# A change to a kernel

A Trainium2 kernel in raw Bass. Each change is traced through the code before it is run; then its result is given, and at the end why.

## The inputs

The reference program's inputs, by name, type and shape:

~~~text
x: float32 [32, 128, 128]
cond_256: float32 [32, 32]
cond_64: float32 [32, 64]
L0_cond_input_basis: float32 [32, 128]
L0_cond_mode_to_rank: float32 [32, 64]
L0_cond_output_basis: float32 [64, 128]
L0_attn_W_q: float32 [128, 128]
L0_attn_W_k: float32 [128, 128]
L0_attn_W_v: float32 [128, 128]
L0_attn_W_o: float32 [128, 128]
L0_attn_gn_weight: float32 [128]
L0_attn_gn_bias: float32 [128]
L0_cond2_rms_w: float32 [128]
L0_cond2_wg_W: float32 [128, 8]
L0_cond2_wg_b: float32 [8]
L0_cond2_gg_W: float32 [32, 8]
L0_cond2_gg_b: float32 [8]
L0_cond2_W1: float32 [8, 128, 256]
L0_cond2_b1: float32 [8, 256]
L0_cond2_W2: float32 [8, 256, 256]
L0_cond2_b2: float32 [8, 256]
L0_cond2_W3: float32 [8, 256, 128]
L0_cond2_b3: float32 [8, 128]
L0_ffn_w_gate: float32 [8, 128]
L0_ffn_W1: float32 [8, 128, 512]
L0_ffn_b1: float32 [8, 512]
L0_ffn_W2: float32 [8, 512, 128]
L0_ffn_b2: float32 [8, 128]
L1_cond_Wqkv: float32 [384, 128]
L1_cond_bqkv: float32 [384]
L1_cond_Wout: float32 [128, 128]
L1_cond_bout: float32 [128]
L1_cond_Wc1: float32 [128, 160]
L1_cond_bc1: float32 [128]
L1_cond_Wc2: float32 [16, 128]
L1_cond_bc2: float32 [16]
L1_cond_We1: float32 [128, 32]
L1_cond_be1: float32 [128]
L1_cond_We2: float32 [128, 128]
L1_cond_be2: float32 [128]
L1_cond_ln_g: float32 [128]
L1_cond_ln_b: float32 [128]
L1_attn_Wq: float32 [128, 1024]
L1_attn_Wk: float32 [128, 1024]
L1_attn_Wv: float32 [128, 1024]
L1_attn_Wb: float32 [128, 8]
L1_attn_Wa: float32 [128, 8]
L1_attn_A_log: float32 [8]
L1_attn_dt_bias: float32 [8]
L1_attn_Wg: float32 [128, 1024]
L1_attn_o_norm_w: float32 [128]
L1_attn_Wo: float32 [1024, 128]
L1_attn_W_fc: float32 [128, 512]
L1_attn_W_proj: float32 [512, 128]
L1_cond2_q_right: float32 [4, 32]
L1_cond2_spectral_gate: float32 [1, 1, 1, 32]
L1_ffn_W_in: float32 [128, 512]
L1_ffn_b_in: float32 [512]
L1_ffn_W_out: float32 [512, 128]
L1_ffn_b_out: float32 [128]
~~~

## The kernel

This version passes the check below. Parts that the changes do not touch are left out, as marked.

~~~python
from contextlib import ExitStack
import concourse.bass as bass
import numpy as np
from concourse import mybir
B = 32
T = 128
D = 128
GB = 4
GROUPS = B // GB
GT = GB * T
NE = 8
HALVES = 2
# ... lines 13 to 20 left out
AX = mybir.AxisListType
class Chain:
    def __init__(self, eng, sem):
        self.eng, self.sem, self.base, self.n = eng, sem, 0, 0
    def turn(self, it, per_turn, before=0):
        self.base, self.n = it * per_turn + before, 0
    def link(self, ins):
        ins.then_inc(self.sem, 1)
        self.n += 1
        self.eng.wait_ge(self.sem, self.base + self.n)
class Memory:
# ... lines 32 to 37 left out
    def sb(self, name, shape, dt=F32):
        return self.ctx.enter_context(self.nc.sbuf_tensor(f"{self.stage}_{name}", shape, dt))
    def ps(self, name, shape, dt=F32):
        return self.ctx.enter_context(self.nc.psum_tensor(f"{self.stage}_{name}", shape, dt))
    def sem(self, name):
        self.sems.append(self.nc.alloc_semaphore(f"{self.stage}_{name}"))
        return self.sems[-1]
# ... lines 45 to 47 left out
SLOTS = 256
TILES = 2 * B * T // SLOTS + NE - 1
# ... lines 50 to 53 left out
def router(m):
# ... lines 55 to 64 left out
    for s in ("logits", "shifted", "exp", "picked", "counted", "placed", "rows_kept"):
        g[s] = m.sem("gate_" + s)
    g["scattered"] = [m.sem(f"scattered{i}") for i in range(PR)]
# ... lines 68 to 75 left out
def gate_shift(nc, ch, g):
    ch.link(nc.vector.tensor_reduce(g["mx"][:], g["lg"][:], AX.X, ALU.max))
    nc.vector.tensor_tensor(g["lg"][:], g["lg"][:], over_experts(g["mx"][:]),
                            ALU.subtract).then_inc(g["shifted"], 1)
# ... lines 80 to 82 left out
def gate_pick(nc, dve, ch, g, c, n):
# ... lines 84 to 86 left out
        last = nc.vector.max(g["t8"][:, b, :], c["e"][:, n * GB + b, :])
# ... lines 88 to 91 left out
        last = nc.vector.match_replace(g["rest"][:, b, :], g["t8"][:, b, :], c["e"][:, n * GB + b, :], 2.0)
    ch.link(last)
    nc.vector.tensor_scalar(g["kept"][:].rearrange("p e b -> p b e"), g["rest"][:, :, 0:NE], 1.5, None, ALU.is_ge).then_inc(g["picked"], 1)
def gate_count(nc, pe, g, w, n, out):
    pe.wait_ge(g["picked"], n + 1)
# ... lines 97 to 99 left out
    nc.tensor.matmul(out[:, 0:NE * GB], w["ones"][:], by_pair, start=True, stop=True)
    nc.tensor.matmul(out[:, NE * GB:2 * NE * GB], w["below"][:], by_pair, start=True, stop=True).then_inc(g["counted"], 1)
def gate_place(nc, dve, ch, g, c, n, counts):
# ... lines 103 to 108 left out
    dve.wait_ge(g["picked"], n + 1)
# ... lines 110 to 131 left out
def tile_tables(nc, ch, g, w, c):
    shape = [128, TILES, NE]
# ... lines 134 to 136 left out
    ch.link(nc.vector.tensor_tensor(g["over"][:], g["cnt"][:].unsqueeze(2).to_broadcast([128, NE, 16]),
                                    w["steps"][:].unsqueeze(1).to_broadcast([128, NE, 16]), ALU.is_gt))
# ... lines 139 to 141 left out
    ch.link(nc.vector.tensor_tensor(g["first"][:], g["ends"][:], g["tiles"][:], ALU.subtract))
# ... lines 143 to 162 left out
    ch.link(nc.vector.tensor_tensor(c["no_token"][:], w["spare"][:], c["no_token"][:], ALU.subtract))
def pair_weights(nc, ch, c, one, total):
    by_block = lambda ap: ap.rearrange("p e b -> p b e")
    ex = c["e"][:, :, 0:NE]
    ch.link(nc.vector.tensor_reduce(total[:], ex, AX.X, ALU.add))
    ch.link(nc.vector.reciprocal(total[:], total[:]))
    for k in range(2):
        ch.link(nc.vector.tensor_tensor(by_block(one[:]), by_block(c["pos"][:]), c["place"][:, k, :].unsqueeze(2).to_broadcast([128, B, NE]), ALU.is_equal))
        ch.link(nc.vector.tensor_tensor(by_block(one[:]), by_block(one[:]), ex, ALU.mult))
        ch.link(nc.vector.tensor_reduce(c["weight"][:, k, :], by_block(one[:]), AX.X, ALU.add))
    ch.link(nc.vector.tensor_tensor(c["weight"][:], c["weight"][:], total[:].unsqueeze(1).to_broadcast([128, 2, B]), ALU.mult))
def mixing_basis(nc, w, c, dram, start_loads):
# ... lines 175 to 282 stand in the diff
    EPS_GN, EPS_RMS = 1e-5, 1e-6
    with ExitStack() as ctx:
        m = Memory(nc, ctx, "ret")
        xT = c["x1T"]
        proj = m.sb("proj", [K, GT])
        hid = m.sb("hid", [R, GT])
# ... lines 289 to 291 left out
        vm = m.sb("vm", [128, 2, GB, HQ * (D + 8)])
# ... lines 293 to 296 left out
        spread = m.sb("spread", [128, GB])
        gmean = m.sb("gmean", [128, GB])
        scale = m.sb("scale", [128, GB])
# ... lines 300 to 307 left out
        g = router(m)
        s_ps = [m.ps(f"sp{i}", [128, HQ, T]) for i in range(HQ)]
        y_ps = [m.ps(f"yp{i}", [128, GT]) for i in range(2)]
# ... lines 311 to 317 stand in the diff
             "primed", "proj_made", "proj_kept", "hid_made", "hid_kept", "q_made", "q_kept", "k_made", "k_kept",
             "v_made", "v_kept", "qm_made", "s_made", "p_made", "raw_kept", "p3_made", "y_made", "means", "mean_made", "spreads",
             "var_made", "affine", "yn_kept", "o_made", "x1_kept", "sq_kept", "turned", "gn_var", "gn_root", "gate_seen", "late_seen", "rms_var", "rms_root",
             "chain", "pool_chain"))
        HD = HQ - 1
        def of_cond(ap, u):
            return ap[:, of_group(u)].unsqueeze(2)
        def own_heads(rows):
            return rows.rearrange("p (k x) -> p k x", k=HQ)[:, :, 0:D].rearrange("p k (q y) -> p k q y", q=HQ)[:, :, :, 0:8]
# ... lines 327 to 334 stand in the diff
                ch = Chain(pool, pool_chain)
                def mask(u, b):
                    pool.wait_ge(raw_kept, u * GB + b + 2)
# ... lines 338 to 340 left out
                def norm_root(n):
                    pool.wait_ge(gn_var, n + 1)
                    nc.gpsimd.tensor_tensor(scale[:], scale[:], minus_half[:], ALU.pow).then_inc(gn_root, 1)
# ... lines 344 to 349 stand in the diff
                    if u < GROUPS:
                        mask(u, 0)
                    if 0 <= r < GROUPS:
# ... lines 353 to 366 left out
            def _(pe):
                def project_1(v):
                    pe.wait_ge(x_in[v], 16)
# ... lines 370 to 373 left out
                    nc.tensor.matmul(xa[0:K, :], w["ibT"][:], xT[:, v, :], start=True, stop=True).then_inc(proj_made, 1)
                def project_2(v):
                    pe.wait_ge(proj_kept, v + 1)
                    nc.tensor.matmul(xa[0:R, :], c["mtr"][:], proj[:], start=True, stop=True).then_inc(hid_made, 1)
                def project_q(v):
                    pe.wait_ge(hid_kept, v + 1)
                    nc.tensor.matmul(xa[:], c["obw"][:, 0:D], hid[:], start=True, stop=True).then_inc(q_made, 1)
                def project_k(v, h):
                    if v >= 2:
                        pe.wait_ge(yn_kept, v - 1)
                    nc.tensor.matmul(y_ps[h][:], c["obw"][:, D:2 * D], hid[:], start=True, stop=True).then_inc(k_made, 1)
# ... lines 385 to 387 left out
                        last = nc.tensor.matmul(xa[:, b * T:(b + 1) * T], hid[:, b * T:(b + 1) * T], c["obw"][:, 2 * D:3 * D],
                                                start=True, stop=True)
                    last.then_inc(v_made, 1)
                def scores(u, half, b):
# ... lines 392 to 396 left out
                    for i in range(HQ):
                        rows = slice(i * 32, (i + 1) * 32)
# ... lines 399 to 416 left out
                def norm_var(n):
                    pe.wait_ge(spreads, n + 1)
                    nc.tensor.matmul(tb[:, 8:8 + GB], w["by8"][:], spread[:], start=True, stop=True).then_inc(var_made, 1)
# ... lines 420 to 425 left out
                        last = nc.tensor.transpose(tb[:, b * T:(b + 1) * T], xT[:, n, b * T:(b + 1) * T], w["ident"][:])
# ... lines 427 to 433 left out
                        last = nc.tensor.matmul(xa[:, b * NE:(b + 1) * NE], xT[:, m, b * T:(b + 1) * T], c["wg1"][:], start=True, stop=True)
# ... lines 435 to 483 left out
            def _(act):
# ... lines 485 to 494 left out
                def keep_raw(u, b):
                    act.wait_ge(s_made, u * GB * HQ + b * HQ + HQ)
                    nc.scalar.copy(pT[:, b % 2, HD * HQ:, :], s_ps[HD][:]).then_inc(raw_kept, 1)
                def norm(n, h):
                    act.wait_ge(affine, n + 1)
                    for b in range(GB):
                        last = nc.scalar.activation(yn[:, b * T:(b + 1) * T], y_ps[h][:, b * T:(b + 1) * T], ACT.Identity,
                                                    bias=shift[:, b:b + 1], scale=scale[:, b:b + 1])
                    last.then_inc(yn_kept, 1)
                def keep_rows(n):
# ... lines 505 to 515 left out
                    nc.scalar.copy(g["pairs"][:, n % PR, :, :, D], w["pair"][:, of_group(n), :]).then_inc(g["rows_kept"], 1)
                act.sem_inc(raw_kept, 1)
                act.wait_ge(primed, 2)
# ... lines 519 to 541 left out
            def _(dve):
                ch = Chain(dve, chain)
                def keep_proj(v):
                    dve.wait_ge(proj_made, v + 1)
                    nc.vector.tensor_tensor(proj[:].rearrange("p (b t) -> p b t", t=T), xa[0:K, :].rearrange("p (b t) -> p b t", t=T),
                                            of_cond(w["condTp"], v).to_broadcast([K, GB, T]), ALU.mult).then_inc(proj_kept, 1)
                def keep_hid(v):
                    dve.wait_ge(hid_made, v + 1)
                    nc.vector.tensor_tensor(hid[:].rearrange("p (b t) -> p b t", t=T), xa[0:R, :].rearrange("p (b t) -> p b t", t=T),
                                            of_cond(w["rankTp"], v).to_broadcast([R, GB, T]), ALU.mult).then_inc(hid_kept, 1)
# ... lines 552 to 577 left out
                def norm_spread(u):
# ... lines 579 to 582 left out
                    nc.vector.tensor_tensor(spread[:], dev[:], mv[:, :, 1], ALU.add).then_inc(spreads, 1)
                def norm_affine(u):
                    dve.wait_ge(var_made, u + 1)
                    nc.vector.tensor_scalar(scale[:], tb[:, 8:8 + GB], EPS_GN, None, ALU.add).then_inc(gn_var, 1)
# ... lines 587 to 591 left out
                def residual(n):
                    dve.wait_ge(o_made, n + 1)
                    nc.vector.tensor_tensor(xT[:, n, :], tb[:], xT[:, n, :], ALU.add).then_inc(x1_kept, 1)
# ... lines 595 to 605 left out
                def gate_norm(n):
                    dve.wait_ge(rms_root, n + 1)
                    dve.wait_ge(gate_seen, n + 1)
                    ch.link(nc.vector.tensor_tensor(g["lg"][:], seen[:, 0:GB * NE].rearrange("p (b e) -> p b e", e=NE), over_experts(rms[:]), ALU.mult))
# ... lines 610 to 617 stand in the diff
                keep_q(0)
                keep_k(0, 0)
                decay(0, 0)
                for u in range(GROUPS + 2):
# ... lines 622 to 674 left out
        nc.gpsimd.indirect_dma_start(results, bass.IndirectOffsetOnAxis(ap=aim[:, t % AR, j:j + 1], axis=0),
                                     y[:, t % YS, j, :], None).then_inc(stored[t % YS], 16)
# ... lines 677 to 679 left out
def tiles_first(nc, m, w, c, dram, E2, loaded_2):
# ... lines 681 to 687 left out
    xT = m.sb("xT", [128, 2, SLOTS])
# ... lines 689 to 695 left out
    gathered = [m.sem(f"gathered{i}") for i in range(XR)]
    stored = [m.sem(f"stored{i}") for i in range(YS)]
    aimed, chain = m.sem("aimed"), m.sem("chain")
    turned, x_kept, staged, h1_made, h1_kept, h2_made, h2_kept, y_made, y_kept = (
        m.sem(s) for s in ("turned", "x_kept", "staged", "h1_made", "h1_kept", "h2_made", "h2_kept", "y_made", "y_kept"))
# ... lines 701 to 714 left out
    def tensor(pe):
        def turn(t):
            pe.wait_ge(gathered[t % XR], 16 * (t // XR + 1))
            if t >= 2:
                pe.wait_ge(x_kept, t - 1)
            for j in range(2):
                last = nc.tensor.transpose(xT_ps[t % 2][:, j * 128:(j + 1) * 128], xg[:, t % XR, j, 0:D], w["ident"][:])
            last.then_inc(turned, 1)
        def first_layer(t):
# ... lines 724 to 727 left out
            for i in range(HT):
                nc.tensor.matmul(h1_ps[t % 2][:, i, :], W1(t, i), xT[:, t % 2, :], start=True, stop=True).then_inc(h1_made, 1)
# ... lines 730 to 755 left out
    def scalar(act):
        def first_layer(t):
            if t >= 2:
                act.wait_ge(h2_made, HT * (t - 1))
            for i in range(HT):
                act.wait_ge(h1_made, HT * (t + 1))
                nc.scalar.activation(h1[:, t % 2, i, :], h1_ps[t % 2][:, i, :], ACT.Relu, bias=b1(t, i)).then_inc(h1_kept, 1)
        def second_layer(t):
            if t >= 2:
                act.wait_ge(y_made, t - 1)
            for i in range(HT):
                act.wait_ge(h2_made, HT * (t + 1))
                nc.scalar.activation(h2[:, t % 2, i, :], h2_ps[t % 2][:, i, :], ACT.Relu, bias=b2(t, i)).then_inc(h2_kept, 1)
# ... lines 769 to 773 left out
    def vector(dve):
        ch = Chain(dve, chain)
        def stage_weights(t):
# ... lines 777 to 779 left out
            nc.vector.tensor_copy(wt[:, t % WR, :], w["E1"][:, bass.ds(e, 1), :].squeeze(1)).then_inc(staged, 1)
        def keep_x(t):
# ... lines 782 to 784 left out
            nc.vector.tensor_copy(xT[:, t % 2, :], xT_ps[t % 2][:, 0:SLOTS]).then_inc(x_kept, 1)
# ... lines 786 to 811 left out
def field_basis(nc, m, w, c, dram, banks):
# ... lines 813 to 827 left out
    first, r_kept, fp_made, var, root, normed, turned, turn_kept, logits, peak, exps, fa, stored, chain = (
        m.sem("f_" + s) for s in ("first", "r_kept", "fp_made", "var", "root", "normed", "turned", "turn_kept",
# ... lines 830 to 834 left out
    def tensor(pe):
        nc.tensor.matmul(c1_ps[:], w["Wc1cT"][:], w["condT"][:], start=True, stop=True)
        nc.tensor.matmul(r_ps[:], w["We1T"][:], w["condT"][:], start=True, stop=True).then_inc(first, 1)
        pe.wait_ge(r_kept, 1)
        nc.tensor.matmul(fp_ps[:], r[:], w["We2T"][:], start=True, stop=False)
        nc.tensor.matmul(fp_ps[:], w["ones"][0:1, 0:B], w["be2"][:], start=False, stop=True).then_inc(fp_made, 1)
        pe.wait_ge(normed, 1)
        nc.tensor.transpose(fpT_ps[:], fp[:], w["ident"][0:B, 0:B]).then_inc(turned, 1)
        pe.wait_ge(turn_kept, 1)
        nc.tensor.matmul(fa_ps[:], fpT[:], w["peT"][:], start=True, stop=True).then_inc(logits, 1)
    def scalar(act):
        nc.scalar.activation(c["expA"][:], w["Alog"][:], ACT.Exp)
        act.wait_ge(var, 1)
        nc.scalar.activation(rstd[:], rstd[:], ACT.Sqrt).then_inc(root, 1)
        act.wait_ge(peak, 1)
        nc.scalar.activation(e[:], fa_ps[:], ACT.Exp, bias=mx[:], accum_out=z[:]).then_inc(exps, 1)
    def vector(dve):
        ch = Chain(dve, chain)
# ... lines 853 to 886 left out
def combine_first(nc, m, w, c, dram, loaded_2, banks, stored, YS):
# ... lines 888 to 895 left out
    weighed, mixed, turned, m_kept, lg_kept, chain = (m.sem("mix_" + s) for s in ("weighed", "mixed", "turned", "m_kept", "lg_kept", "chain"))
# ... lines 897 to 908 left out
    def tensor(pe):
        def turn(u):
            pe.wait_ge(mixed, u + 1)
            if u >= 2:
                pe.wait_ge(m_kept, u - 1)
            for b in range(GB):
                last = nc.tensor.transpose(turn_ps[u % 2][:, b * T:(b + 1) * T], g["pairs"][:, u % PR, b, 0, 0:D], w["ident"][:])
            last.then_inc(turned, 1)
# ... lines 917 to 952 left out
        ch = Chain(dve, chain)
# ... lines 954 to 1003 left out
def tiles_second(nc, m, w, c, dram):
# ... lines 1005 to 1011 left out
    xT = m.sb("xT", [128, 2, SLOTS])
# ... lines 1013 to 1019 left out
    aimed, chain = m.sem("aimed"), m.sem("chain")
    turned, x_kept, staged, h_made, h_kept, y_made, y_kept = (
        m.sem(s) for s in ("turned", "x_kept", "staged", "h_made", "h_kept", "y_made", "y_kept"))
# ... lines 1023 to 1033 left out
    def tensor(pe):
        def turn(t):
            pe.wait_ge(gathered[t % XR], 16 * (t // XR + 1))
            if t >= 2:
                pe.wait_ge(x_kept, t - 1)
            for j in range(2):
                last = nc.tensor.transpose(xT_ps[t % 2][:, j * 128:(j + 1) * 128], xg[:, t % XR, j, 0:D], w["ident"][:])
            last.then_inc(turned, 1)
# ... lines 1042 to 1073 left out
        ch = Chain(dve, chain)
# ... lines 1075 to 1107 left out
def combine_second(nc, m, w, c, dram, turn_ps, stored, YS):
    YR = 3
    yt = m.sb("yt", [128, YR, GB, 2, D])
    rows = m.sb("rows", [128, 2, GB, D])
# ... lines 1112 to 1115 left out
    weighed, mixed, turned, x_kept, padded, primed = (m.sem("mix_" + s) for s in ("weighed", "mixed", "turned", "x_kept", "padded", "primed"))
# ... lines 1117 to 1137 left out
                last = nc.tensor.transpose(turn_ps[u % 2][:, b * T:(b + 1) * T], rows[:, u % 2, b, :], w["ident"][:])
# ... lines 1139 to 1148 left out
            nc.vector.tensor_tensor(x2T[:, u % 2, :], turn_ps[u % 2], c["x1T"][:, u, :], ALU.add).then_inc(x_kept, 1)
# ... lines 1150 to 1181 left out
def field_attention(nc, w, c, dram):
    NH, HQ, GH = 16, 4, 8
    SCALE = HEAD_DIM ** -0.5
    EPS = 1e-6
    with ExitStack() as ctx:
        m = Memory(nc, ctx, "field")
        xT = m.sb("xT", [128, 2, GT])
        qT = m.sb("qT", [128, 2, GT])
# ... lines 1190 to 1192 left out
        vm = m.sb("vm", [128, 2, GB, HQ * (D + 8)])
# ... lines 1194 to 1217 left out
        raw = m.sb("raw", [128, GB, 2 * GH])
# ... lines 1219 to 1229 left out
        x_in = [m.sem(f"x_in{i}") for i in range(2)]
# ... lines 1231 to 1239 left out
        with nc.Block() as block:
# ... lines 1241 to 1275 left out
            def _(pool):
# ... lines 1277 to 1307 left out
                def root(u):
# ... lines 1309 to 1311 left out
                    nc.gpsimd.tensor_tensor(dg[:], w["ident"][:].unsqueeze(1).to_broadcast([128, GB, T]),
                                            r[:].unsqueeze(2).to_broadcast([128, GB, T]), ALU.mult).then_inc(s["dg_made"], 1)
# ... lines 1314 to 1339 left out
            def _(pe):
# ... lines 1341 to 1360 left out
                def scores(n, half, b, pair, group):
# ... lines 1362 to 1366 left out
                    for i in (2 * pair, 2 * pair + 1):
                        rows = slice(i * 32, (i + 1) * 32)
                        nc.tensor.matmul(s_ps[i][:], qT[rows, half, b * T:(b + 1) * T], km[rows, half, :, b * T:(b + 1) * T],
                                         start=True, stop=True).then_inc(s["s_made"], 1)
                def turn(n, slot, i):
                    pe.wait_ge(s["exps"], n * HQ + i + 1 + EXPS0)
                    pe.wait_ge(s["pt_kept"], n * HQ + i - 1 + TURNED0)
                    for k in range(HQ):
                        last = nc.tensor.transpose(pt_ps[i % 2][:, k, :], p[:, slot, i * HQ + k, :], w["ident"][:])
                    last.then_inc(s["turned"], 1)
# ... lines 1377 to 1387 left out
                        last = nc.tensor.transpose(xa[:, b * T:(b + 1) * T], fe[:, h, b, :, :].rearrange("p h d -> p (h d)"), w["ident"][:])
# ... lines 1389 to 1402 left out
                    nc.tensor.matmul(xa[:], w["ones"][:], dg[:].rearrange("p b t -> p (b t)"), start=True, stop=True).then_inc(s["rt_made"], 1)
# ... lines 1404 to 1408 left out
                        last = nc.tensor.transpose(bank[0:GB * GH, at:at + T], al[:, g, :, :].rearrange("p b h -> p (b h)"), w["ident"][:])
# ... lines 1410 to 1544 left out
            def _(dve):
# ... lines 1546 to 1628 left out
                before = ch.n
                LINKS = 2
# ... lines 1631 to 1673 left out
def delta_rule(nc, w, dram, x3, late, start_late, late_in):
    H, HH = 8, 4
    BL, NB = 32, 4
    AHEAD = RING = 8
# ... lines 1678 to 1687 left out
    with ExitStack() as ctx:
# ... lines 1689 to 1711 left out
        prod = m.sb("prod", [128, BL * BL // 4])
# ... lines 1713 to 1729 left out
        n_ps = m.ps("np", [128, GT])
# ... lines 1731 to 1765 left out
        with nc.Block() as block:
# ... lines 1767 to 1887 left out
            def _(pe):
# ... lines 1889 to 1893 left out
                def project_kq(p, units):
                    for u in units:
# ... lines 1896 to 1900 left out
                        ps = x_ps[h // HH][:, h % HH, :]
# ... lines 1902 to 1970 left out
                        last = nc.tensor.transpose(w_ps[:, j, :], og[:, h, :], w["ident"][:])
# ... lines 1972 to 2008 left out
                def step(t, k):
                    r, q, p, before, g = Row(t, k), Row(t, k + AHEAD), Row(t, k + AHEAD + 1), Row(t, k - 1), group_of(t, k)
# ... lines 2011 to 2082 left out
            def _(act):
# ... lines 2084 to 2136 left out
                def step(t, k):
                    r, p, before, g = Row(t, k), Row(t, k + AHEAD + 1), Row(t, k - 1), group_of(t, k)
# ... lines 2139 to 2180 left out
            def _(pool):
                ch = Chain(pool, s["inverting"])
                def inverses(p, lanes=slice(0, 128), late=None):
# ... lines 2184 to 2191 left out
                    own = dd[lanes, :, :]
                    ch.link(nc.gpsimd.tensor_tensor(own, ll[lanes, :, :].rearrange("p j i -> p i j"), minus[lanes, :].unsqueeze(2).to_broadcast([n, BL, BL]), ALU.mult))
                    ch.link(nc.gpsimd.tensor_tensor(own.rearrange("p i j -> p (i j)")[:, 0:BL * BL:BL + 1], w["ones"][lanes, 0:BL], w["ones"][lanes, 0:BL], ALU.mult))
# ... lines 2195 to 2220 left out
                before = ch.n
# ... lines 2222 to 2234 left out
            def _(dve):
# ... lines 2236 to 2262 left out
                def solve(r, wave):
# ... lines 2264 to 2266 left out
                    for pair, g in pieces(wave):
                        rows, two, at = slice(g * BL, (g + 1) * BL), slice(2 * pair, 2 * pair + 2), slice(2 * pair % HH, 2 * pair % HH + 2)
# ... lines 2269 to 2343 left out
                def step(t, k):
                    r, q, before, g = Row(t, k), Row(t, k + AHEAD), Row(t, k - 1), group_of(t, k)
# ... lines 2346 to 2380 left out
                ch.link(nc.vector.tensor_copy(eye[:], w["ident"][:].unsqueeze(1).to_broadcast([128, H, T])))
                nc.vector.tensor_scalar(w["dWo"][:], w["dWo"][:], w["onw"][:], None, ALU.mult).then_inc(s["folded"], 1)
# ... lines 2383 to 2392 left out
                before = ch.n
# ... lines 2394 to 2396 left out
def last_layer(nc, w, dram, x3):
# ... lines 2398 to 2401 left out
    with ExitStack() as ctx:
# ... lines 2403 to 2424 left out
        out_stored = [m.sem(f"out_stored{i}") for i in range(2)]
# ... lines 2426 to 2428 left out
        s = {n: m.sem(n) for n in names}
        pieces = lambda g: 2 if g == 0 else 1
        before = lambda g: sum(pieces(i) for i in range(g))
        def parts(g, first):
            return [slice(first + i * 2 // pieces(g), first + (i + 1) * 2 // pieces(g)) for i in range(pieces(g))]
        with nc.Block() as block:
            @block.sync
            def _(sp):
                sp.dma_start(xp[:], dram["xpT"][GROUPS, :, :]).then_inc(s["x_in"], 16)
                sp.dma_start(xs[:], dram["x2T"][GROUPS, :, :]).then_inc(s["x_in"], 16)
# ... lines 2439 to 2444 left out
            def _(pe):
# ... lines 2446 to 2451 left out
                def spread(k):
                    pe.wait_ge(s["peak_made"], k + 1)
                    nc.tensor.matmul(s_ps[0:1, 0:128], peak[:], w["ident"][:], start=True, stop=True).then_inc(s["peak_turned"], 1)
                    pe.wait_ge(s["one_made"], k + 1)
                    nc.tensor.matmul(s_ps[:, 128:129], w["ones"][0:1, :], one[:], start=True, stop=True).then_inc(s["one_spread"], 1)
# ... lines 2457 to 2463 left out
                def output(g):
                    if g > 1:
                        pe.wait_ge(s["o_kept"], g - 1)
                    for i in range(pieces(g)):
                        for high in range(2):
                            pe.wait_ge(s["t_high" if high else "t_low"], before(g) + i + 1)
                            for j in range(*parts(g, 2 * high)[i].indices(HT)):
                                first, final = i == 0 and high == 0 and j == 0, j == HT - 1
# ... lines 2472 to 2475 left out
                pe.wait_ge(s["x_in"], 32)
# ... lines 2477 to 2496 left out
            def _(act):
                def keep_xr(g):
                    act.wait_ge(s["xr_made"], g + 1)
                    nc.scalar.copy(xr[:, g, :], turn_ps[g % 2][:]).then_inc(s["xr_kept"], 1)
# ... lines 2501 to 2505 left out
                def round_low(g):
                    for i, part in enumerate(parts(g, 0)):
                        act.wait_ge(s["t_low_made"], before(g) + i + 1)
                        nc.scalar.activation(f2[:, g % 3, part, :], f2[:, g % 3, part, :], ACT.Identity, bias=shift[:]).then_inc(s["t_low"], 1)
                keep_xr(0)
                act.wait_ge(s["x_in"], 32)
# ... lines 2512 to 2522 left out
                act.wait_ge(s["scaled"], 1)
# ... lines 2524 to 2528 left out
            def _(pool):
                def round_high(g):
                    for i, part in enumerate(parts(g, 2)):
                        pool.wait_ge(s["t_high_made"], before(g) + i + 1)
                        nc.gpsimd.tensor_tensor(f2[:, g % 3, part, :], f2[:, g % 3, part, :],
                                                shift[:].unsqueeze(2).to_broadcast([128, part.stop - part.start, GT]), ALU.add).then_inc(s["t_high"], 1)
                pool.wait_ge(s["x_in"], 32)
# ... lines 2536 to 2548 left out
            def _(dve):
                ch = Chain(dve, s["chain"])
                def peak_of_xr(g):
                    dve.wait_ge(s["xr_kept"], g + 1)
                    nc.vector.tensor_reduce(am[:, g:g + 1], xr[:, g, :], AX.X, ALU.max, apply_absolute_value=True).then_inc(s["am_made"], 1)
                def scale(k):
# ... lines 2555 to 2558 left out
                    nc.vector.tensor_reduce(one[:], s_ps[0:1, 0:128], AX.X, ALU.max).then_inc(s["one_made"], 1)
# ... lines 2560 to 2587 left out
                nc.vector.reciprocal(r2[:], r2[:]).then_inc(s["r2_made"], 1)
# ... lines 2589 to 2598 left out
                scale(0)
                ch.link(nc.vector.tensor_scalar(gsc[:], w["in_scale"][:], sc[:, 0:1], None, ALU.mult))
                nc.vector.reciprocal(gsc[:], gsc[:]).then_inc(s["scaled"], 1)
# ... lines 2602 to 2605 left out
                scale(1)
                ch.link(nc.vector.reciprocal(isc[:], sc[:, 1:2]))
# ... lines 2608 to 2610 left out
                round_hidden(2)
                for g in range(GROUPS):
                    output(g)
                    if g + 3 < GROUPS:
# ... lines 2615 to 2621 stand in the diff
           "pair": (128, B, 2), "steps": (128, 16),
           "region": (128, NE), "region_tile": (128, NE), "slot": (128, 2), "spare": (128, TILES, 2)}
EXPERTS_2 = {"E2": (128, NE, PACKED)}
ROUTED = {"e": ((128, B, 2 * NE), F32), "pos": ((128, NE, B), F32), "place": ((128, 2, B), F32), "weight": ((128, 2, B), F32),
          "owner": ((1, TILES), I32), "where": ((1, TILES), I32), "valid": ((128, TILES, 2), F32), "no_token": ((128, TILES, 2), F32),
          "x1T": ((128, GROUPS, GT), F32)}
FIELDS = {"Wc1cT": (32, 128), "Wc1xT": (128, 128), "We1T": (32, 128), "We2T": (128, 128), "be2": (1, 128), "be1": (128, 1),
          "bc1": (128, 1), "lng": (32, 128), "lnb": (32, 128), "peT": (128, 128), "Alog": (128, 8), "WqT1": (128, 128),
          "WkT1": (128, 128), "WvT1": (128, 128), "bq": (128, 1), "bk": (128, 1), "bvb": (128, 128), "bvc": (128, 1), "Wc2T": (128, 16),
          "bc2b": (128, 16), "WoutT": (128, 128), "bout": (128, 1), "eps6": (128, 1), "Wba": (128, 16), "dtb": (128, 8)}
DELTA = {"dWq": (128, 1024), "dWk": (128, 1024), "dWv": (128, 1024), "dWg": (128, 1024), "dWo": (128, 8, 128),
         "onw": (128, 1), "offblock": (128, 128), "headrow": (128, 2, 32), "headpick": (128, 8)}
LAST = {"Wfc": (128, 512), "Wproj": (128, 4, 128), "qleft_all": (128, 32), "qright": (128, 4), "qleft": (128, 4),
# ... lines 2635 to 2641 stand in the diff
    dram = {"xT": I["xT"], "outT": outT}
    for name, shape in (("x2T", (GROUPS + 3, 128, GT)), ("pairs", (NE * CAP, ROW)),
                        ("y1", (2 * B * T + TILES * SLOTS, D)), ("y2", (2 * B * T + TILES * SLOTS, D)), ("fa", (B, T)),
                        ("aT", (GROUPS + 2, 128, GT)), ("hT", (GROUPS + 2, 128, GT)), ("beta", (GROUPS + 2, T, 32)),
# ... lines 2646 to 2657 stand in the diff
        for k in names:
            for name in sets[k]:
                sp.dma_start(w[name][:], I[name]).then_inc(loaded[k], 16)
# ... lines 2661 to 2666 stand in the diff
            def _(sp):
                if not started:
                    start(sp, k)
                sp.wait_ge(loaded[k], 16 * len(sets[k]))
    with ExitStack() as layer1:
        place(layer1, SHARED)
        place(layer1, DELTA)
        with ExitStack() as field:
            for name, shape in KEPT.items():
                c[name] = field.enter_context(nc.sbuf_tensor(f"c_{name}", shape, F32))
            place(field, HEADS)
            place(field, FIELDS)
            with ExitStack() as layer0:
                place(layer0, EXPERTS)
                for name, (shape, dt) in ROUTED.items():
                    c[name] = layer0.enter_context(nc.sbuf_tensor(f"c_{name}", shape, dt))
                with ExitStack() as mixing:
# ... lines 2684 to 2691 stand in the diff
                experts_second(nc, w, c, dram)
            field_attention(nc, w, c, dram)
        arrived("delta")
        x3 = layer1.enter_context(nc.sbuf_tensor("w_x3", (128, GROUPS, GT), F32))
        late = layer1.enter_context(nc.sbuf_tensor("w_late", (128, sum(int(np.prod(shape[1:])) for shape in LAST.values())), F32))
        for name, shape in TURNED.items():
            w[name] = layer1.enter_context(nc.sbuf_tensor(f"w_{name}", shape, F32))
        at = 0
        for name, shape in LAST.items():
            size = int(np.prod(shape[1:]))
            w[name] = late[:, at:at + size] if len(shape) == 2 else late[:, at:at + size].rearrange("p (a b) -> p a b", b=shape[2])
# ... lines 2703 to 2705 left out
def laid_out(i):
    f = np.float32
    turned = lambda z: np.ascontiguousarray(z.T)
    column = lambda z: z[:, None]
    tiles = lambda z, n: z.reshape(n, 128, -1).transpose(1, 0, 2)
    rows = lambda z, n=128: np.broadcast_to(z[None], (n, z.shape[0]))
    behind = lambda z: np.concatenate([z, np.zeros((z.shape[0], GB), f)], 1)
    eye = np.eye(128, dtype=f)
    head, pos, block = np.arange(128) // 8, np.arange(T), np.arange(T) // 32
    a = {}
    xT = i["x"].reshape(GROUPS, GT, D).transpose(0, 2, 1)
# ... lines 2717 to 2722 stand in the diff
    a["wgb"], a["ggb"] = i["L0_cond2_wg_b"][None], i["L0_cond2_gg_b"][None]
    a["by8"] = ((head[:, None] == head[None]) / 8).astype(f)
    a["WoT"], a["gnw"], a["gnb"] = turned(i["L0_attn_W_o"]), column(i["L0_attn_gn_weight"]), column(i["L0_attn_gn_bias"])
    gamma = (1 - 2.0 ** (-5.0 - head))[:, None]
    a["grown"] = np.stack([gamma ** pos / np.sqrt(8.0), gamma ** -pos.astype(np.float64)], 1).astype(f)
    a["causal"] = (pos[None] >= pos[:, None]).astype(f)
    a["inquarter"] = (head[:, None] % 4 == np.arange(4)[None]).astype(f)
    a["condTp"], a["rankTp"] = behind(i["cond_256"].T), behind(i["cond_64"].T)
    across = lambda z: np.broadcast_to(z[None], (128,) + z.shape)
    a["E1"] = np.concatenate([i["L0_cond2_W1"].transpose(1, 0, 2), i["L0_cond2_W2"].reshape(NE, 2, 128, 256).transpose(2, 0, 1, 3).reshape(128, NE, 512),
                              i["L0_cond2_W3"].reshape(NE, 2, 128, D).transpose(2, 0, 1, 3).reshape(128, NE, 256)]
                             + [i["L0_cond2_" + k].reshape(NE, 2, 128).transpose(2, 0, 1) for k in ("b1", "b2")] + [across(i["L0_cond2_b3"])], 2)
    a["E2"] = np.concatenate([i["L0_ffn_W1"].transpose(1, 0, 2), i["L0_ffn_W2"].reshape(NE, 4, 128, D).transpose(2, 0, 1, 3).reshape(128, NE, 512),
                              i["L0_ffn_b1"].reshape(NE, 4, 128).transpose(2, 0, 1), across(i["L0_ffn_b2"])], 2)
    a["wg2"] = turned(i["L0_ffn_w_gate"])
    a["below"], a["count"] = (pos[:, None] < pos[None]).astype(f), rows(pos.astype(f))
# ... lines 2739 to 2748 left out
    inv = f(10000.0) ** np.repeat(np.arange(0, D, 2, dtype=f) / f(D), 2)
# ... lines 2750 to 2765 left out
    spread = lambda q: q[part].transpose(0, 2, 1).reshape(128, 4)
# ... lines 2767 to 2776 left out
def kernel(**inputs):
# ... lines 2778 to 2782 left out
    I = {k: nc.dram_tensor(f"in_{k}_dram", shape, F32, kind="ExternalInput").ap() for k, shape in INPUTS.items()}
# ... lines 2784 to 2787 left out
~~~

## The check

Each version is built for the chip and then run in the instruction-level simulator with its race detector on. The run must end, and the outputs must be finite and agree with the reference within bounds. A version can fail by a data race, a semaphore race, a deadlock, NaN or inf, wrong values, a read of memory that it has not written, or a refusal by the build. The simulator fills memory that was never written with NaN and refuses most reads of bytes that still belong to an earlier tile.

## Change 1, to the kernel above

~~~diff
--- before.py
+++ after.py
@@ -175,108 +175,100 @@
     K, R = 32, 64
     with ExitStack() as ctx:
         m = Memory(nc, ctx, "basis")
-        a = m.sb("a", [R + K, R])
-        cols = m.sb("cols", [R + K, R])
-        diag = m.sb("diag", [R, 2, R])
-        rp = m.sb("rp", [R + K, 1])
-        fac = m.sb("fac", [R + K, 1])
-        cross = m.sb("cross", [R + K, 1])
-        row1 = m.sb("row1", [R + K, R])
-        qs = m.sb("qs", [R + K, R])
-        q0 = m.sb("q0", [K, R])
-        prod = m.sb("prod", [K, R])
-        sgn = m.sb("sgn", [K, R])
+        rows = [m.sb("rows_low", [K, R + K]), m.sb("rows_high", [K, R])]
+        rawT = m.sb("rawT", [K, 2, K])
+        bc = m.sb("bc", [K, R + K])
+        over = [m.sb(f"over{i}", [K, K]) for i in range(2)]
+        own = m.sb("own", [K, 2, K])
+        inv = m.sb("inv", [K, 2])
+        root = m.sb("root", [K, 2])
+        fac = m.sb("fac", [K, 1])
+        scaled = m.sb("scaled", [K, R])
+        prod = m.sb("prod", [K, 2, K])
+        sgn = m.sb("sgn", [K, 2])
+        qT = m.sb("qT", [K, 2, K])
         gg = m.sb("gg", [K, B, NE])
         bias = m.sb("bias", [1, NE])
         brow = m.sb("brow", [1, B, NE])
-        gram_ps = m.ps("gramp", [R, R])
-        row_ps = m.ps("rowp", [R + K, 2, R])
+        low_ps = m.ps("lowp", [K, R])
+        high_ps = m.ps("highp", [K, K])
+        cut_ps = m.ps("cutp", [K, R])
         obw_ps = m.ps("obwp", [R, 3 * D])
-        sum_ps = m.ps("sump", [K, R])
         gb_ps = m.ps("gbp", [128, B * NE])
-        gram, folded, picked, spread, moved, products, sums, gate_rows, gate_bias, roots, emptied, chain, done = (
-            m.sem(s) for s in ("gram", "folded", "picked", "spread", "moved", "products", "sums",
-                               "gate_rows", "gate_bias", "roots", "emptied", "chain", "done"))
-        LINKS = 7
+        gram, folded, gate_rows, gate_bias, scaled_made, cut, inverted, roots, emptied, chain, pool_chain = (
+            m.sem(s) for s in ("gram", "folded", "gate_rows", "gate_bias", "scaled", "cut", "inverted", "roots", "emptied",
+                               "chain", "pool_chain"))
         with nc.Block() as block:
             @block.sync
             def _(sp):
-                sp.dma_start(a[R:R + K, :], w["raw_dram"]).then_inc(moved, 16)
                 start_loads(sp)
-                sp.wait_ge(done, 1)
-                sp.dma_start(q0[:], qs[R:R + K, :]).then_inc(moved, 16)
             @block.gpsimd
             def _(pool):
+                ch = Chain(pool, pool_chain)
+                ch.link(nc.gpsimd.tensor_tensor(bias[:], w["wgb"][:], w["ggb"][:], ALU.add))
+                nc.gpsimd.tensor_copy(brow[:], bias[:].unsqueeze(1).to_broadcast([1, B, NE]))
+                nc.gpsimd.tensor_tensor(gg[:], w["condT"][:].unsqueeze(2).to_broadcast([K, B, NE]),
+                                        w["ggW"][:].unsqueeze(1).to_broadcast([K, B, NE]), ALU.mult).then_inc(gate_rows, 1)
                 nc.gpsimd.memset(c["none"][:], 0.0).then_inc(emptied, 1)
+                nc.gpsimd.memset(c["gball"][:, 0:GB, :], 0.0)
             @block.scalar
             def _(act):
+                nc.scalar.activation(c["wg1"][:], w["wg1"][:], ACT.Identity, scale=w["rms_w"][:])
                 act.wait_ge(emptied, 1)
                 for k in range(FILLS):
                     act.dma_start(dram["pairs"].rearrange("(k p n) r -> k p (n r)", k=FILLS, p=128)[k, :, :], c["none"][:]).then_inc(c["filled"], 16)
-                act.wait_ge(spread, R // 2 + 1)
-                nc.scalar.activation(qs[:], row_ps[:, 0, :], ACT.Sqrt).then_inc(roots, 1)
+                act.wait_ge(folded, 1)
+                nc.scalar.copy(c["obw"][:], obw_ps[:])
+                act.wait_ge(gate_bias, 1)
+                nc.scalar.copy(c["gball"][:, GB:, :].rearrange("p b e -> p (b e)"), gb_ps[:])
+                act.wait_ge(inverted, 1)
+                nc.scalar.activation(root[:], inv[:], ACT.Sqrt).then_inc(roots, 1)
             @block.tensor
             def _(pe):
-                nc.tensor.matmul(gram_ps[:], w["raw"][:], w["raw"][:], start=True, stop=True).then_inc(gram, 1)
+                nc.tensor.matmul(low_ps[:], w["raw"][:, 0:K], w["raw"][:], start=True, stop=True)
+                nc.tensor.matmul(high_ps[:], w["raw"][:, K:R], w["raw"][:, K:R], start=True, stop=True).then_inc(gram, 1)
                 nc.tensor.matmul(obw_ps[:], w["OBT"][:], w["WqkvT"][:], start=True, stop=True).then_inc(folded, 1)
                 pe.wait_ge(gate_rows, 1)
                 nc.tensor.matmul(gb_ps[:], w["ones"][0:K, :], gg[:].rearrange("p b e -> p (b e)"), start=True, stop=False)
                 nc.tensor.matmul(gb_ps[:], w["ones"][0:1, :], brow[:].rearrange("p b e -> p (b e)"),
                                  start=False, stop=True).then_inc(gate_bias, 1)
-                with pe.Fori(0, R // 2 + 1) as turn:
-                    pe.wait_ge(picked, turn + 1)
-                    nc.tensor.matmul(row_ps[:].rearrange("p c r -> p (c r)"), w["ones"][0:R, 0:R + K],
-                                     diag[:].rearrange("p c r -> p (c r)"), start=True, stop=True).then_inc(spread, 1)
-                pe.wait_ge(products, 1)
-                nc.tensor.matmul(sum_ps[:], w["ones"][0:K, 0:K], prod[:], start=True, stop=True).then_inc(sums, 1)
+                pe.wait_ge(scaled_made, 1)
+                nc.tensor.matmul(cut_ps[:], rows[0][:, K:R], scaled[:], start=True, stop=True).then_inc(cut, 1)
             @block.vector
             def _(dve):
                 ch = Chain(dve, chain)
-                nc.vector.tensor_scalar(c["wg1"][:], w["wg1"][:], w["rms_w"][:], None, ALU.mult)
-                ch.link(nc.vector.tensor_tensor(bias[:], w["wgb"][:], w["ggb"][:], ALU.add))
-                nc.vector.tensor_copy(brow[:], bias[:].unsqueeze(1).to_broadcast([1, B, NE]))
-                nc.vector.tensor_tensor(gg[:], w["condT"][:].unsqueeze(2).to_broadcast([K, B, NE]),
-                                        w["ggW"][:].unsqueeze(1).to_broadcast([K, B, NE]), ALU.mult).then_inc(gate_rows, 1)
+                def eliminate(half):
+                    t, width = rows[half], rows[half].shape[1]
+                    for j in range(K):
+                        ch.link(nc.vector.stream_shuffle(bc[:, j:width], t[:, j:width], [j] * K))
+                        ch.link(nc.vector.reciprocal(over[half][:, j:j + 1], bc[:, j:j + 1]))
+                        if j + 1 < K:
+                            ch.link(nc.vector.scalar_tensor_tensor(fac[:], t[:, j:j + 1], over[half][:, j:j + 1], w["pivots"][:, j:j + 1],
+                                                                   ALU.mult, ALU.mult))
+                            ch.link(nc.vector.scalar_tensor_tensor(t[:, j + 1:], bc[:, j + 1:width], fac[:], t[:, j + 1:], ALU.mult, ALU.add))
+                    ch.link(nc.vector.tensor_tensor(own[:, half, :], over[half][:], w["ident"][0:K, 0:K], ALU.mult))
+                nc.vector.transpose(rows[0][:, R:], w["raw"][:, 0:K])
+                nc.vector.transpose(rows[1][:, K:], w["raw"][:, K:])
+                nc.vector.transpose(rawT[:].rearrange("p h k -> p (h k)"), w["raw"][:])
                 dve.wait_ge(gram, 1)
-                ch.link(nc.vector.scalar_tensor_tensor(a[0:R, :], w["ident"][0:R, 0:R], 1e-4, gram_ps[:], ALU.mult, ALU.add))
-                dve.wait_ge(folded, 1)
-                nc.vector.tensor_copy(c["obw"][:], obw_ps[:])
-                nc.vector.memset(c["gball"][:, 0:GB, :], 0.0)
-                dve.wait_ge(gate_bias, 1)
-                nc.vector.tensor_copy(c["gball"][:, GB:, :].rearrange("p b e -> p (b e)"), gb_ps[:])
-                dve.wait_ge(moved, 16)
-                before = ch.n
-                def eliminate(turn):
-                    col = [bass.ds(turn * 2 + j, 1) for j in range(2)]
-                    nc.vector.tensor_tensor(diag[:], w["ident"][0:R, 0:R].unsqueeze(1).to_broadcast([R, 2, R]),
-                                            a[0:R, bass.ds(turn * 2, 2)].unsqueeze(2).to_broadcast([R, 2, R]), ALU.mult).then_inc(picked, 1)
-                    ch.link(nc.vector.tensor_copy(cols[:, col[0]], a[:, col[0]]))
-                    dve.wait_ge(spread, turn + 1)
-                    ch.link(nc.vector.reciprocal(rp[:], row_ps[:, 0, col[0]]))
-                    nc.vector.tensor_copy(row1[:], row_ps[:, 1, :])
-                    nc.vector.scalar_tensor_tensor(fac[:], cols[:, col[0]], -1.0, rp[:], ALU.mult, ALU.mult)
-                    ch.link(nc.vector.scalar_tensor_tensor(cross[:], row_ps[:, 0, col[1]], -1.0, rp[:], ALU.mult, ALU.mult))
-                    nc.vector.scalar_tensor_tensor(row1[:], row_ps[:, 0, :], cross[:], row1[:], ALU.mult, ALU.add)
-                    ch.link(nc.vector.scalar_tensor_tensor(a[:], row_ps[:, 0, :], fac[:], a[:], ALU.mult, ALU.add))
-                    nc.vector.tensor_copy(cols[:, col[1]], a[:, col[1]])
-                    ch.link(nc.vector.reciprocal(rp[:], row1[:, col[1]]))
-                    ch.link(nc.vector.scalar_tensor_tensor(fac[:], cols[:, col[1]], -1.0, rp[:], ALU.mult, ALU.mult))
-                    ch.link(nc.vector.scalar_tensor_tensor(a[:], row1[:], fac[:], a[:], ALU.mult, ALU.add))
-                with dve.Fori(0, R // 4) as pair:
-                    ch.turn(pair, 2 * LINKS, before)
-                    for k in range(2):
-                        eliminate(pair * 2 + k)
-                ch.turn(0, 0, before + R // 2 * LINKS)
-                nc.vector.tensor_tensor(diag[:, 0, :], w["ident"][0:R, 0:R], cols[0:R, :], ALU.mult).then_inc(picked, 1)
+                nc.vector.scalar_tensor_tensor(rows[1][:, 0:K], w["ident"][0:K, 0:K], 1e-4, high_ps[:], ALU.mult, ALU.add)
+                ch.link(nc.vector.scalar_tensor_tensor(rows[0][:, 0:R], w["ident"][0:K, 0:R], 1e-4, low_ps[:], ALU.mult, ALU.add))
+                eliminate(0)
+                ch.link(nc.vector.tensor_reduce(inv[:, 0:1], own[:, 0, :], AX.X, ALU.add))
+                nc.vector.tensor_scalar(scaled[:], rows[0][:, K:], inv[:, 0:1], None, ALU.mult).then_inc(scaled_made, 1)
+                ch.link(nc.vector.tensor_tensor(prod[:, 0, :], rows[0][:, R:], rawT[:, 0, :], ALU.mult))
+                dve.wait_ge(cut, 1)
+                ch.link(nc.vector.tensor_tensor(rows[1][:], rows[1][:], cut_ps[:], ALU.subtract))
+                eliminate(1)
+                nc.vector.tensor_reduce(inv[:, 1:2], own[:, 1, :], AX.X, ALU.add).then_inc(inverted, 1)
+                ch.link(nc.vector.tensor_tensor(prod[:, 1, :], rows[1][:, K:], rawT[:, 1, :], ALU.mult))
+                ch.link(nc.vector.tensor_reduce(sgn[:], prod[:], AX.X, ALU.add))
+                ch.link(nc.vector.tensor_scalar(sgn[:], sgn[:], 0.0, 2.0, ALU.is_ge, ALU.mult))
                 dve.wait_ge(roots, 1)
-                ch.link(nc.vector.reciprocal(qs[:], qs[:]))
-                nc.vector.tensor_tensor(qs[:], qs[:], cols[:], ALU.mult).then_inc(done, 1)
-                dve.wait_ge(moved, 32)
-                nc.vector.tensor_tensor(prod[:], q0[:], w["raw"][:], ALU.mult).then_inc(products, 1)
-                dve.wait_ge(sums, 1)
-                ch.link(nc.vector.tensor_scalar(sgn[:], sum_ps[:], 0.0, 2.0, ALU.is_ge, ALU.mult))
-                ch.link(nc.vector.tensor_scalar(sgn[:], sgn[:], -1.0, None, ALU.add))
-                nc.vector.tensor_tensor(c["mtr"][:], sgn[:], q0[:], ALU.mult).then_inc(done, 1)
+                ch.link(nc.vector.scalar_tensor_tensor(sgn[:], sgn[:], -1.0, root[:], ALU.add, ALU.mult))
+                nc.vector.tensor_scalar(qT[:, 0, :], rows[0][:, R:], sgn[:, 0:1], None, ALU.mult)
+                ch.link(nc.vector.tensor_scalar(qT[:, 1, :], rows[1][:, K:], sgn[:, 1:2], None, ALU.mult))
+                nc.vector.transpose(c["mtr"][:], qT[:].rearrange("p h k -> p (h k)"))
 def retention(nc, w, c, dram, landed):
     NH, HQ = 16, 4
     K, R = 32, 64
@@ -311,7 +303,7 @@
         xa = m.ps("xa", [128, GT])
         tb = m.ps("tb", [128, GT])
         logit_ps, count_ps = xa[:, 0:GB * NE], xa[:, 64:64 + 2 * GB * NE]
-        x_in = [m.sem(f"x_in{u}") for u in range(GROUPS)]
+        x_in = c["x_in"]
         (primed, proj_made, proj_kept, hid_made, hid_kept, q_made, q_kept, k_made, k_kept, v_made, v_kept, qm_made,
          s_made, p_made, raw_kept, p3_made, y_made, means, mean_made, spreads, var_made, affine, yn_kept, o_made, x1_kept, sq_kept, turned,
          gn_var, gn_root, gate_seen, late_seen, rms_var, rms_root, chain, pool_chain) = (m.sem(s) for s in (
@@ -327,8 +319,6 @@
         with nc.Block() as block:
             @block.sync
             def _(sp):
-                for u in range(GROUPS):
-                    sp.dma_start(xT[:, u, :], dram["xT"][u, :, :]).then_inc(x_in[u], 16)
                 landed(sp)
             @block.gpsimd
             def _(pool):
@@ -344,6 +334,7 @@
                 def gate_root(n):
                     pool.wait_ge(rms_var, n + 1)
                     nc.gpsimd.tensor_tensor(rms[:], rms[:], minus_half[:], ALU.pow).then_inc(rms_root, 1)
+                nc.gpsimd.memset(vm[:], 0.0).then_inc(primed, 2)
                 ch.link(nc.gpsimd.memset(minus_half[:], -0.5))
                 for u in range(GROUPS + 4):
                     n, r, q = u - 1, u - 2, u - 4
@@ -610,8 +601,6 @@
                     ch.link(nc.vector.tensor_tensor(g["lg"][:], g["lg"][:], c["gball"][:, GB + n * GB:GB + (n + 1) * GB, :], ALU.add))
                     gate_shift(nc, ch, g)
                 gate_prime(nc, ch, g, w, c)
-                nc.vector.memset(vm[:], 0.0).then_inc(primed, 2)
-                dve.wait_ge(primed, 2)
                 dve.sem_inc(p_made, HD)
                 keep_proj(0)
                 keep_hid(0)
@@ -2615,7 +2604,7 @@
                         round_hidden(g + 3)
 SHARED = {"ident": (128, 128), "ones": (128, 128), "mean": (128, 128)}
 HEADS = {"inquarter": (128, 4), "condT": (32, 32)}
-MIXING = {"raw": (32, 64), "OBT": (128, 64), "WqkvT": (128, 384), "wg1": (128, 8), "rms_w": (128, 1), "wgb": (1, 8),
+MIXING = {"raw": (32, 64), "pivots": (32, 32), "OBT": (128, 64), "WqkvT": (128, 384), "wg1": (128, 8), "rms_w": (128, 1), "wgb": (1, 8),
           "ggb": (1, 8), "ggW": (32, 8), "ibT": (128, 32), "by8": (128, 128), "WoT": (128, 128),
           "gnw": (128, 1), "gnb": (128, 1), "grown": (128, 2, 128), "causal": (128, 128), "condTp": (32, 36), "rankTp": (64, 36)}
 EXPERTS = {"E1": (128, NE, PACKED), "wg2": (128, 8), "below": (128, 128), "count": (128, 128),
@@ -2635,7 +2624,7 @@
         "right_sign": (128, 4), "left_sign": (128, 4), "sgate": (128, 1), "same": (128, 128), "WinT": (128, 4, 128),
         "Wout2": (128, 4, 128), "bin": (128, 4), "bout2": (128, 1)}
 TURNED = {"win": (128, 4, 128), "rotT": (128, 128), "in_scale": (128, 4)}
-BASIS = ("raw", "OBT", "WqkvT", "ones", "wg1", "rms_w", "wgb", "ggb", "condT", "ggW", "ident")
+BASIS = ("raw", "pivots", "OBT", "WqkvT", "ones", "wg1", "rms_w", "wgb", "ggb", "condT", "ggW", "ident")
 KEPT = {"wg1": (128, 8), "obw": (64, 384), "gball": (128, GB + B, 8), "mtr": (32, 64), "c1b": (128, 2 * GB + B), "expA": (128, 8), "bqs": (128, 1)}
 INPUTS = {"xT": (GROUPS + 2, 128, GT), **SHARED, **HEADS, **MIXING, **EXPERTS, **EXPERTS_2, **FIELDS, **DELTA, **LAST}
 def program(nc, I, outT):
@@ -2646,12 +2635,13 @@
                         ("alpha", (GROUPS + 2, 32, T)), ("lanes", (2, 4, 32, 32, 32)), ("inverses", (2, 4, 32, 32, 32)),
                         ("xpT", (GROUPS + 2, 128, GT))):
         dram[name] = nc.dram_tensor(name, shape, F32, kind="Internal").ap()
-    w, c = {"raw_dram": I["raw"]}, {}
+    w, c = {}, {}
     def place(ctx, names):
         for name, shape in names.items():
             w[name] = ctx.enter_context(nc.sbuf_tensor(f"w_{name}", shape, F32))
     first = {**MIXING, **SHARED, **HEADS}
     sets = {"basis": {name: first.pop(name) for name in BASIS}, "mixing": first, "experts": EXPERTS, "fields": FIELDS, "delta": DELTA, "last": LAST}
+    c["x_in"] = [nc.alloc_semaphore(f"x_in{u}") for u in range(GROUPS)]
     c["filled"], loaded_2 = nc.alloc_semaphore("filled"), nc.alloc_semaphore("experts_2_loaded")
     loaded = {k: nc.alloc_semaphore(f"{k}_loaded") for k in sets}
     def start(sp, *names):
@@ -2661,6 +2651,12 @@
     def landed(sp, *names):
         for k in names:
             sp.wait_ge(loaded[k], 16 * len(sets[k]))
+    def start_all(sp):
+        start(sp, "mixing")
+        for u in range(GROUPS):
+            sp.dma_start(c["x1T"][:, u, :], dram["xT"][u, :, :]).then_inc(c["x_in"][u], 16)
+        start(sp, "experts", "fields", "delta")
+        landed(sp, "mixing")
     def arrived(k, started=True):
         with nc.Block() as block:
             @block.sync
@@ -2684,8 +2680,7 @@
                     place(mixing, MIXING)
                     c["none"] = mixing.enter_context(nc.sbuf_tensor("c_none", (128, NE * CAP // FILLS // 128 * ROW), F32))
                     arrived("basis", started=False)
-                    mixing_basis(nc, w, c, dram, lambda sp: start(sp, "mixing", "experts", "fields", "delta"))
-                    arrived("mixing")
+                    mixing_basis(nc, w, c, dram, start_all)
                     retention(nc, w, c, dram, lambda sp: landed(sp, "experts", "fields"))
                 place(layer0, EXPERTS_2)
                 experts_first(nc, w, c, dram, I["E2"], loaded_2)
@@ -2717,6 +2712,7 @@
     a["xT"] = np.concatenate([xT, np.zeros((2, D, GT), f)])
     a["ident"], a["ones"], a["mean"] = eye, np.ones((128, 128), f), np.full((128, 128), 1 / D, f)
     a["condT"] = turned(i["cond_256"])
+    a["pivots"] = -(np.arange(32)[:, None] > np.arange(32)[None]).astype(f)
     a["raw"], a["OBT"], a["ibT"] = i["L0_cond_mode_to_rank"], turned(i["L0_cond_output_basis"]), turned(i["L0_cond_input_basis"])
     a["WqkvT"] = np.concatenate([i["L0_attn_W_" + k].T for k in "qkv"], 1)
     a["wg1"], a["rms_w"], a["ggW"] = i["L0_cond2_wg_W"], column(i["L0_cond2_rms_w"]), i["L0_cond2_gg_W"]
~~~

### Trace

1. Inventory of the diff, in order.
- Basis tensors: `a`, `cols`, `diag`, `rp`, `cross`, `row1`, `qs`, `q0` give way to `rows` ([32,96] and [32,64]), `rawT`, `bc`, `over`, `own`, `inv`, `root`, `fac`, `scaled`, `prod`, `sgn`, `qT`.
- PSUM: `low_ps`, `high_ps`, `cut_ps`, `obw_ps`, `gb_ps`, five tensors as before.
- Semaphores: `scaled_made`, `cut`, `inverted`, `pool_chain` are new; `picked`, `spread`, `moved`, `products`, `sums`, `done` are gone.
- Gate rows and bias move to GpSimd; the `wg1` scaling and the `obw`/`gball` copies move to ScalarE.
- Retention: `x_in` becomes global, its loads move to `start_all`, and the `vm` memset moves to GpSimd.
- Input `pivots` [32,32] is added; `arrived("mixing")` becomes `landed(sp, "mixing")` in the basis block.

2. PSUM and the first matmuls. `low_ps` = raw[:,0:32]^T raw is [32,64] and `high_ps` is [32,32]. Contraction is over partitions 0-31 and each output is below 2 KiB. Before there were also five tensors, with sizes 256, 512, 1536, 256 and 1024 bytes; packed end to end, `obw_ps` would have straddled a bank, so tensors evidently take a bank each. Five banks fit in eight. The accumulated pair into `gb_ps` is consecutive on PE with `start` on the first only. ScalarE reads `obw_ps` while PE may write `gb_ps`, and those are different banks.

3. Initial contents of `rows`. `nc.vector.transpose(rows[0][:, R:], w["raw"][:, 0:K])` fills columns 64-95; the next fills `rows[1]` columns 32-63. The third transposes [32,64] into `rawT` as two 32x32 blocks, which is the block form the Trainium skill gives for VectorE in "VectorE: DVE Perf Modes". The two `scalar_tensor_tensor` lines fill columns 0-63 and 0-31, each with one PSUM input. Only the last is linked. Do the transposes finish before the elimination reads? VectorE is a strict FIFO, and a wait on the last one's completion covers the ones before it. All columns are written before `stream_shuffle`.

4. Elimination, by hand.
- Half 0, j=0: `bc[:, 0:96]` is row 0 on every partition and `over[:,0]` is 1/pivot. `fac` = t[:,0] * over * pivots[:,0], and pivots[:,0] is -1 for rows 1..31, 0 for row 0. Then t[:,1:96] += bc[:,1:96] * fac. Both widths are 95.
- j=15: mask [15]*32, columns 15-95, and rows 16..31 change.
- j=31: shuffle and reciprocal only, since no row of this half lies below.
- `own` = over * ident picks 1/pivot of row p on partition p, and the reduction gives `inv[:,0]`.

Every dependent pair has `ch.link` between, including the per-partition `fac` and `over` scalars, which would be stale otherwise. All operands start at partition 0, so no quadrant mismatch exists.

5. The Schur step. `scaled` = rows[0][:,32:96] * inv is [32,64]. PE computes rows[0][:,32:64]^T @ scaled = U12^T D^-1 [U12, Q'], size [32,64]. `rows[1] - cut_ps` then gives the reduced block and the reduced raw rows, the right algebra for L D L^T. PE waits on `scaled_made`; DVE waits on `cut`. Meanwhile DVE only reads `rows[0]` and writes `prod[:,0,:]`, so no conflict.
- Half 1: width is 64 and j runs 0-31 on `rows[1]`; `bc` is reused after linked reads.

6. Signs and output. `inv[:,1:2]` increments `inverted`; ScalarE computes `root` from both columns; DVE waits on `roots`. `prod` [32,2,32] reduces to [32,2]. `is_ge, mult` gives 0 or 2, and `(sgn - 1) * root` gives the signed factor. The unscaled sum has the same sign as the scaled one. `qT` halves are transposed blockwise into `mtr` [32,64], so column 32h+k is vector 32h+k, as before. The first `qT` write is unlinked but precedes the linked one in FIFO. The final transpose has no increment; the block's end orders it, in the way the old unsignalled `c["obw"]` copy reached retention.
- Precision: gram is 64x64 of rank 32 plus 1e-4, so late pivots are small. The old elimination had the same cancellation in fp32; the blocked order changes rounding only. Some risk remains.

7. Deadlock in the basis block. PE: gram, folded, wait `gate_rows` (GpSimd, which waits on nothing but itself), gb, wait `scaled_made`, cut. ScalarE: `emptied`, `folded`, `gate_bias`, `inverted`. DVE: `gram`, `cut`, `roots`. The order is `scaled_made`, `cut`, `inverted`, `roots`, with no cycle. The chain counts 1+127+1+1+1+127+5 = 263; whether a semaphore may reach that is not stated in the Trainium skill as an 8-bit limit, and nothing printed suggests one.

8. GpSimd. `bias` is linked before `brow` reads it. `brow` lacks an increment; `gate_rows` sits on `gg`. "GPSIMD Engine Reference" warns that cores are not held to each other, yet `brow` lies on partition 0 and core 0 finishes it before its share of `gg`, and completion needs all eight cores. So `brow` is done at `gate_rows`. No PSUM operand occurs. The memset of `gball[:, 0:GB]` is disjoint from ScalarE's `gball[:, GB:]`.

9. `pivots`. It is in `MIXING` (placed, in `INPUTS`) and in `BASIS` (loaded before the basis block), and `a["pivots"]` is [32,32] float. `-(...).astype(f)` negates after the cast, so it is legal. Growth is 128 bytes per partition; the total cannot be formed.

10. Moved loads. `c["x1T"]` is allocated from `ROUTED` before `mixing`, so the DMA in the basis block has a live destination. `x_in` is allocated outside `Memory`, so no stage end clears it through `m.sems`; `pe.wait_ge(x_in[v], 16)` still guards each slice. The removed `arrived("mixing")` is matched by `landed(sp, "mixing")` before the basis block closes.

11. `vm`. The GpSimd memset increments `primed` by 2 and ScalarE keeps `act.wait_ge(primed, 2)`. Could DVE write `vm` without its removed wait? The writer of `vm` falls in left-out lines. The retained ScalarE wait points to ScalarE as the writer, and the removed DVE wait followed DVE's own memset. The printed DVE lines never touch `vm`. GpSimd waits on nothing before the memset, so ScalarE cannot hang there.

12. Weighing. No printed line yields a failure. The riskiest new access is the GpSimd memset of `vm` beside its later writer, closed by `act.wait_ge(primed, 2)`; next is the rounding of the blocked factorisation. The forecast is a pass, with residual doubt on unseen `vm` users, semaphore and SBUF totals, and precision.

Verdict before the run: it passes the check (chance of passing: 80 in 100).

### Result

The version read memory that it had not written, or went out of bounds.

~~~text
RuntimeError: Attempt to read data for sbuf tensor w_region (id: 58) accessed memory that's uninitialized
~~~

## Trying a fix

The message says that a read touched `w_region` before its load had written it. `region` belongs to `EXPERTS`, so its DMA counts toward `loaded["experts"]`. `mixing_basis` names no such table. The first reader is likely in retention, in the left-out body of `gate_prime`, which the vector queue calls before `keep_proj(0)`. `landed(sp, "experts", "fields")` holds only the sync queue there. Formerly the loads had the long elimination and `arrived("mixing")` to land behind. `start_all` now puts eight `x1T` loads ahead of `experts`, the basis is rewritten, and `landed(sp, "mixing")` counts no routing table. The repair is to land `region` before retention. Its neighbours `below`, `count`, `pair` and `steps` share the slip, so every `EXPERTS` table except the large `E1` joins the `mixing` set, which the basis block already waits for; `E1` keeps its later wait.

~~~diff
--- before.py
+++ after.py
@@ -2640,6 +2640,7 @@
         for name, shape in names.items():
             w[name] = ctx.enter_context(nc.sbuf_tensor(f"w_{name}", shape, F32))
-    first = {**MIXING, **SHARED, **HEADS}
-    sets = {"basis": {name: first.pop(name) for name in BASIS}, "mixing": first, "experts": EXPERTS, "fields": FIELDS, "delta": DELTA, "last": LAST}
+    tables = {name: shape for name, shape in EXPERTS.items() if name != "E1"}
+    first = {**MIXING, **SHARED, **HEADS, **tables}
+    sets = {"basis": {name: first.pop(name) for name in BASIS}, "mixing": first, "experts": {"E1": EXPERTS["E1"]}, "fields": FIELDS, "delta": DELTA, "last": LAST}
     c["x_in"] = [nc.alloc_semaphore(f"x_in{u}") for u in range(GROUPS)]
     c["filled"], loaded_2 = nc.alloc_semaphore("filled"), nc.alloc_semaphore("experts_2_loaded")
~~~

All small routing tables are issued before `x1T`, and the basis block cannot close until `loaded["mixing"]` has its full count, so every queue of retention finds them written. Both the loads and the waits take their counts from `sets`, so they stay equal, and `place(layer0, EXPERTS)` still allocates the tables first. No memory or semaphore is added. A left-out reader of `E1` within retention, or a hidden fault in the factorisation or in the `vm` priming, remains possible. Chance of passing: 84 in 100.

The patched version passed the check.

The run confirms that the patched version ends with correct outputs. It names no first reader, so `gate_prime` stays a guess at left-out lines; the patched version was not run on a chip. The patch cures the missing order: block end now holds every engine until the tables land. It gives up the overlap of those loads with retention, and holds back even `wg2`, which no printed retention line reads. The try lists `count` and `steps` as sharing the slip, but no printed line places a reader of either in retention. No other printed line shows a need to mend.

## Why change 1 failed

An engine may read a loaded table only after a wait that proves the load complete, such as one for its full semaphore count. The wait may be its own, or another engine's if the reader then waits for a later signal of that engine or has passed the end of the block that holds the wait. The skill page "DMA: Bandwidth & Descriptors" says that data has landed only at that count, so a chip could read stale tables too. In the printed lines, `gate_count` reads `w["below"]` after only `pe.wait_ge(g["picked"], n + 1)`; lines 97 to 99 of it are left out, and the reader of `region` that the message reports is not printed.

In the kernel before the change, `dve.wait_ge(moved, 32)` waited for the `q0` DMA, which the sync queue issued behind the experts loads; the change deletes both. Its full count, on all 16 SDMA engines, shows that those earlier loads had landed too, and the block end passed this on to every engine. The eight `x1T` loads now put ahead are 256 KiB each.

The trace in hindsight. Step 10 went wrong. It held that "The removed `arrived("mixing")` is matched by `landed(sp, "mixing")`", which is true for that set, and stopped there. It did not check whether the sets issued behind it had landed by their first reader. `gate_count` is a printed retention read, and `EXPERTS` lists its `below` beside `region`; the only printed wait for that set in the stage is on the sync engine.

Step 12 said that no printed line yields a failure, which overlooks that read, and it therefore named the wrong risks: the patched version passes with the `vm` memset and the blocked factorisation as the change wrote them. Step 11 inferred the writer of `vm` from a retained wait, which is weak evidence and did not decide this case. The recounts hold: 127 links per elimination, 263 in total.

To carry over. When a change reorders preload DMAs or alters the work that hid them, list each loaded set's first reader and find the wait that orders it, either its own or one that reaches it through a semaphore or a block end. A wait executed by the sync engine inside the same block does not by itself hold back the compute engines.
